# Wide-and-deep recommender forward pass over 26 embedding tables

A Trainium2 kernel in raw Bass, and a series of changes to it. Each change is traced through the code, then its result is given.

With the check's inputs B is 512 in four chunks, LAST is 46 and BLOCKS is 49. Embedding rows arrive by gpsimd gathers and by single-row DMAs, the tensor engine transposes them into two turn banks, the scalar engine copies them to emb_t for the first layer, and the vector engine adds them into emb_sum. Table 12 is instead picked by one-hot matmuls that accumulate in total[0]. Tables 23 and 24 come last, chunk by chunk, interleaved with the two hidden layers, and each output chunk is a sigmoid of the embedding sum, the deep product and the wide term. Every engine runs its own instruction list, and only counting semaphores order the engines and DMAs against each other.

## The inputs

The reference program's inputs, by name, type and shape:

~~~text
r_numerical: float32 [512, 13]
r_cat_features: int32 [26, 512]
L0_rec_tables: float32 [26, 6250, 128]
L0_rec_w_wide: float32 [13, 1]
L0_rec_b_wide: float32 [1]
L0_rec_W1: float32 [3341, 256]
L0_rec_b1: float32 [256]
L0_rec_W2: float32 [256, 128]
L0_rec_b2: float32 [128]
L0_rec_W3: float32 [128, 1]
L0_rec_b3: float32 [1]
~~~

## The kernel

This version passes the check below.

~~~python
from contextlib import ExitStack
import concourse.bass as bass
from concourse import mybir
F32 = mybir.dt.float32
I32 = mybir.dt.int32
U8 = mybir.dt.uint8
ALU = mybir.AluOpType
ACT = mybir.ActivationFunctionType
P = 128
LATE_TABLES = (23, 24)
LATE = len(LATE_TABLES)
SLOTS = 6
BY_SYNC = [(0, 2), (0, 3)]
BY_SCALAR = [(0, 1)]
REGS = 32
ROWS_A_STEP = 4
PICK_TABLE = 12
PICK_RING = 6
PICK_PIECE = 4
W1_CUTS = [0, 2, 8, 17, 26]
def build(nc, num, cat, tables, w_wide, b_wide, W1, b1, W2, b2, W3, b3, out):
    B, NUM = num.shape
    T, V, D = tables.shape
    H1, H2 = W2.shape
    CH = B // P
    KH = H1 // P
    K0 = NUM + 1
    BODY = T - LATE
    TILES = LATE * CH
    ROW = D * 4
    PER = V // P
    REST = V - PER * P
    BLOCKS = PER + 1
    HALF = CH // 2
    HW = HALF * P
    PIECES = PER // PICK_PIECE + 1
    assert 0 < REST <= P and PER % PICK_PIECE == 0
    assert LATE == 2 and B == CH * P and D == P and H2 == P and KH == 2 and T * CH <= P and W1_CUTS[-1] == T
    assert all(t == 0 for t, c in BY_SYNC + BY_SCALAR)
    OTHERS = [t for t in range(1, T) if t not in LATE_TABLES and t != PICK_TABLE]
    PARTS = [(t, q) for t in OTHERS[:-4] for q in range(2)] + [(0, 0)]
    PARTS += [(t, q) for t in OTHERS[-4:-1] for q in range(2)] + [(0, 1)]
    PARTS += [(t, q) for t in OTHERS[-1:] for q in range(2)]
    LAST = len(PARTS)
    assert HALF == 2 and LAST == (BODY - 1) * 2 and PARTS[0][1] == 0 and PARTS[1][1] == 1
    PICK_PARTS = (2, LAST - 8)
    PICK_END = LAST - 7
    def tiles(i):
        t, q = PARTS[i]
        return [(t, q + 2 * j) for j in range(HALF)]
    def blocks(i):
        lo, hi = PICK_PARTS
        return range((i - lo) * BLOCKS // (hi - lo), (i + 1 - lo) * BLOCKS // (hi - lo)) if lo <= i < hi else range(0)
    def rows_apart(t, c):
        return (t, c) in BY_SYNC + BY_SCALAR
    BODY_TILES = [(0, 0)] + [tile for i in range(LAST) for tile in tiles(i) if tile != (0, 0) and not rows_apart(*tile)]
    assert BODY_TILES[1] == (1, 0)
    def part_of(t, c):
        return PARTS.index((t, c % 2))
    def by_pool(i):
        return sum(not rows_apart(t, c) for t, c in tiles(i))
    rows = tables.rearrange("t v d -> (t v) d")
    row_bytes = tables.bitcast(U8).rearrange("t v d -> t (v d)")
    ctx = ExitStack()
    with ctx:
        def sb(name, shape, dt=F32):
            return ctx.enter_context(nc.sbuf_tensor(name, shape, dt))
        def bank(name):
            return ctx.enter_context(nc.psum_tensor(name, [P, 512], F32))
        def sem(name):
            return ctx.enter_context(nc.semaphore(name))
        def chunk(c):
            return slice(c * P, (c + 1) * P)
        def late_turn(n):
            return turn[(LAST + n) % 2][:, 0:P]
        def first_half(k, q):
            return first_layer[k][q][:, 0:HW]
        def first_chunk(k, c):
            return first_layer[k][c % 2][:, chunk(c // 2)]
        def second_chunk(c):
            return first_layer[0][c % 2][:, HW + c // 2 * P:HW + (c // 2 + 1) * P]
        def total_of(c):
            return total[c % 2][:, 0:D]
        def by_halves(ap):
            return ap.rearrange("x (j q p) -> x q j p", j=HALF, q=2)
        def sum_chunk(c):
            return emb_sum[:, c % 2, chunk(c // 2)]
        first_cat = sb("first_cat", [P, 1], I32)
        next_cat = sb("next_cat", [P, 1], I32)
        next_lim = sb("next_lim", [P, 1])
        next_neg = sb("next_neg", [P, 1])
        next_sum = sb("next_sum", [P, 1])
        next_row = sb("next_row", [P, 1], I32)
        first_lim = sb("first_lim", [P, 1])
        first_neg = sb("first_neg", [P, 1])
        first_row = sb("first_row", [P, 1], I32)
        cat_sb = sb("cat_sb", [T * CH, P], I32)
        cat_lim = sb("cat_lim", [T * CH, P])
        cat_neg = sb("cat_neg", [T * CH, P])
        cat_row = sb("cat_row", [T * CH, P])
        cat_byte = sb("cat_byte", [T * CH, P], I32)
        base = sb("base", [P, T, CH], I32)
        row_idx = sb("row_idx", [P, T * CH], I32)
        ident = sb("ident", [P, P])
        w1 = sb("w1", [P, T, H1])
        w1_num = sb("w1_num", [NUM, H1])
        vec_rows = sb("vec_rows", [KH + 2, P])
        vec_cols = sb("vec_cols", [P, KH + 2])
        b1_col, b2_col, w3_col = vec_cols[:, 0:KH], vec_cols[:, KH:KH + 1], vec_cols[:, KH + 1:KH + 2]
        ones = sb("ones", [P, D])
        w3_wide = sb("w3_wide", [P, D])
        w_wide_sb = sb("w_wide_sb", [K0, 1])
        w2 = sb("w2", [P, KH, H2])
        b3_sb = sb("b3_sb", [P, 1])
        table_warm = sb("table_warm", [1, 1])
        num_sb = sb("num_sb", [P, CH, K0])
        num_t = sb("num_t", [K0, B])
        wide = sb("wide", [P, CH])
        emb = sb("emb", [P, T, CH, D])
        emb_t = sb("emb_t", [P, SLOTS, HW])
        emb_sum = sb("emb_sum", [P, 2, HW])
        late_t = sb("late_t", [P, TILES, P])
        h1 = sb("h1", [P, KH, B])
        h2 = sb("h2", [H2, B])
        y = sb("y", [P, CH, D])
        block_rows = sb("block_rows", [P, BLOCKS, D])
        pick_cat = sb("pick_cat", [P, B], I32)
        pick_lim = sb("pick_lim", [P, B])
        pick_neg = sb("pick_neg", [P, B])
        pick_row = sb("pick_row", [P, B])
        row_int = sb("row_int", [P, BLOCKS], I32)
        row_no = sb("row_no", [P, BLOCKS])
        hot = sb("hot", [P, PICK_RING, B])
        pick_t = sb("pick_t", [P, B])
        first_layer = [[bank(f"first_layer{k}_{q}") for q in range(2)] for k in range(KH)]
        turn = [bank(f"turn{i}") for i in range(2)]
        total = [bank(f"total{i}") for i in range(2)]
        idx_bank, num_bank = total
        pick_bank = total[0]
        wide_cols, vec_place = total[0][:, 0:CH], total[1][:, 0:KH + 2]
        first_loaded = sem("first_loaded")
        next_loaded = sem("next_loaded")
        cat_loaded = sem("cat_loaded")
        num_loaded = sem("num_loaded")
        w1_num_loaded = sem("w1_num_loaded")
        small_loaded = sem("small_loaded")
        w1_loaded = [sem(f"w1_loaded{i}") for i in range(len(W1_CUTS) - 1)]
        ident_steps = sem("ident_steps")
        base_ready = sem("base_ready")
        ones_ready = sem("ones_ready")
        vecs_ready = sem("vecs_ready")
        w3_ready = sem("w3_ready")
        first_steps = sem("first_steps")
        next_steps = sem("next_steps")
        cat_steps = sem("cat_steps")
        index_turned = sem("index_turned")
        rows_ready = sem("rows_ready")
        bytes_ready = sem("bytes_ready")
        fetched = {tile: sem(f"fetched{tile[0]}_{tile[1]}") for tile in BY_SYNC + BY_SCALAR}
        pick_cat_loaded = sem("pick_cat_loaded")
        blocks_loaded = [sem(f"blocks_loaded{i}") for i in range(PIECES)]
        row_int_ready = sem("row_int_ready")
        row_no_ready = sem("row_no_ready")
        pick_steps = sem("pick_steps")
        hot_ready = sem("hot_ready")
        hot_used = sem("hot_used")
        pick_copied = sem("pick_copied")
        pick_added = sem("pick_added")
        num_turned = sem("num_turned")
        num_copied = sem("num_copied")
        wide_done = sem("wide_done")
        vecs_turned = sem("vecs_turned")
        wide_ready = sem("wide_ready")
        gathered = [sem(f"gathered{t}_{q}") for t, q in PARTS]
        turned = sem("turned")
        copied = sem("copied")
        added = sem("added")
        used = sem("used")
        late_gathered = [sem(f"late_gathered{n}") for n in range(TILES)]
        late_turned = sem("late_turned")
        late_copied = sem("late_copied")
        late_added = sem("late_added")
        h1_low_done = sem("h1_low_done")
        h1_high_done = sem("h1_high_done")
        h1_low_ready = sem("h1_low_ready")
        h1_high_ready = sem("h1_high_ready")
        h2_done = sem("h2_done")
        h2_ready = sem("h2_ready")
        final_done = sem("final_done")
        y_ready = sem("y_ready")
        stored = sem("stored")
        SMALL = 7
        def load_piece(eng, i):
            lo, hi = i * PICK_PIECE, (i + 1) * PICK_PIECE
            if hi <= PER:
                eng.dma_start(block_rows[:, lo:hi, :],
                              tables[PICK_TABLE, 0:PER * P, :].rearrange("(p j) d -> p j d", j=PER)[:, lo:hi, :]
                              ).then_inc(blocks_loaded[i], 16)
            else:
                eng.dma_start(block_rows[0:REST, PER, :], tables[PICK_TABLE, PER * P:V, :]).then_inc(blocks_loaded[i], 16)
        def load_places(eng, t, c, lo):
            regs = [eng.alloc_register(f"at{c}_{lo + i}") for i in range(REGS)]
            eng.load(regs, cat_byte[t * CH + c:t * CH + c + 1, lo:lo + REGS])
            return regs
        def fetch_row(eng, reg, t, c, b):
            at = eng.snap(reg, donate=True, min_val=0, max_val=(V - 1) * ROW)
            eng.dma_start(emb[b:b + 1, t, c, :].bitcast(U8), row_bytes[t:t + 1, bass.ds(at, ROW)]
                          ).then_inc(fetched[t, c], 16)
        block = ctx.enter_context(nc.Block())
        @block.sync
        def _(sp):
            with nc.allow_non_contiguous_dma(reason="one index for each partition"):
                sp.dma_start(first_cat[:, :], cat[0:1, 0:P].rearrange("a p -> p a")).then_inc(first_loaded, 16)
            for i, loaded in enumerate(w1_loaded):
                lo, hi = W1_CUTS[i], W1_CUTS[i + 1]
                sp.dma_start(w1[:, lo:hi, :], W1[NUM + lo * D:NUM + hi * D, :].rearrange("(t d) n -> d t n", d=D)
                             ).then_inc(loaded, 16)
            sp.wait_ge(bytes_ready, 1)
            for t, c in BY_SYNC:
                for lo in range(0, P, REGS):
                    regs = load_places(sp, t, c, lo)
                    for i in range(REGS):
                        fetch_row(sp, regs[i], t, c, lo + i)
                    del regs
            for c in range(CH):
                sp.wait_ge(y_ready, c + 1)
                sp.dma_start(out[chunk(c), :], y[:, c, :]).then_inc(stored, 16)
            sp.wait_ge(stored, 16 * CH)
        @block.gpsimd
        def _(gp):
            nc.gpsimd.memset(ident[:, :], 0.0).then_inc(ident_steps, 1)
            gp.wait_ge(ident_steps, 1)
            nc.gpsimd.affine_select(out=ident[:, :], in_=ident[:, :], compare_op=ALU.not_equal, fill=1.0,
                                    base=0, pattern=[[-1, P]], channel_multiplier=1).then_inc(ident_steps, 1)
            nc.gpsimd.iota(base[:, :, :], pattern=[[V, T], [0, CH]], base=0,
                           channel_multiplier=0).then_inc(base_ready, 1)
            nc.gpsimd.iota(row_int[:, 0:PER], pattern=[[1, PER]], base=0, channel_multiplier=PER
                           ).then_inc(row_int_ready, 1)
            nc.gpsimd.iota(row_int[:, PER:BLOCKS], pattern=[[1, 1]], base=PER * P, channel_multiplier=1
                           ).then_inc(row_int_ready, 1)
            def gather(t, c, index, landed):
                nc.gpsimd.indirect_dma_start(emb[:, t, c, :], None, rows, bass.IndirectOffsetOnAxis(ap=index, axis=0)
                                             ).then_inc(landed, 16)
            def column(t, c):
                return row_idx[:, t * CH + c:t * CH + c + 1]
            gp.wait_ge(first_steps, 3)
            gather(0, 0, first_row[:, :], gathered[part_of(0, 0)])
            gp.wait_ge(next_steps, 4)
            gather(1, 0, next_row[:, :], gathered[part_of(1, 0)])
            gp.wait_ge(rows_ready, 1)
            for t, c in BODY_TILES[2:]:
                gather(t, c, column(t, c), gathered[part_of(t, c)])
            for n in range(TILES):
                c, g = divmod(n, LATE)
                gather(LATE_TABLES[g], c, column(LATE_TABLES[g], c), late_gathered[n])
        @block.tensor
        def _(pe):
            pe.wait_ge(ident_steps, 2)
            pe.wait_ge(cat_steps, 3)
            nc.tensor.transpose(idx_bank[:, 0:T * CH], cat_row[:, :],
                                ident[0:T * CH, 0:T * CH]).then_inc(index_turned, 1)
            pe.wait_ge(num_loaded, 16)
            pe.wait_ge(ones_ready, 1)
            for c in range(CH):
                mm = nc.tensor.transpose(num_bank[0:K0, chunk(c)], num_sb[:, c, :], ident[:, :])
            mm.then_inc(num_turned, 1)
            pe.wait_ge(num_copied, 1)
            pe.wait_ge(w1_num_loaded, 16)
            for q in range(2):
                cols = by_halves(num_t[0:NUM, :])[:, q, :, :]
                for k in range(KH):
                    nc.tensor.matmul(first_half(k, q), w1_num[:, chunk(k)], cols, start=True, stop=True)
            pe.wait_ge(small_loaded, 16 * SMALL)
            for c in range(CH):
                mm = nc.tensor.matmul(wide_cols[:, c:c + 1], num_t[:, chunk(c)], w_wide_sb[:, :],
                                      start=True, stop=True)
            mm.then_inc(wide_done, 1)
            nc.tensor.transpose(vec_place, vec_rows[:, :],
                                ident[0:KH + 2, 0:KH + 2]).then_inc(vecs_turned, 1)
            def turn_part(i):
                if by_pool(i):
                    pe.wait_ge(gathered[i], 16 * by_pool(i))
                if i >= 2:
                    pe.wait_ge(added, i - 1)
                for j, (t, c) in enumerate(tiles(i)):
                    if (t, c) in fetched:
                        pe.wait_ge(fetched[t, c], 16 * P)
                    mm = nc.tensor.transpose(turn[i % 2][:, chunk(j)], emb[:, t, c, :], ident[:, :])
                mm.then_inc(turned, 1)
            def wait_w1(t, seen=set()):
                part = max(i for i, lo in enumerate(W1_CUTS) if lo <= t)
                if part not in seen:
                    pe.wait_ge(w1_loaded[part], 16)
                    seen.add(part)
            def sum_part(i):
                t, q = PARTS[i]
                wait_w1(t)
                pe.wait_ge(copied, i + 1)
                for k in range(KH):
                    mm = nc.tensor.matmul(first_half(k, q), w1[:, t, chunk(k)], emb_t[:, i % SLOTS, :],
                                          start=False, stop=False, skip_group_check=True)
                mm.then_inc(used, 1)
            def pick_block(j):
                if j % PICK_PIECE == 0:
                    pe.wait_ge(blocks_loaded[j // PICK_PIECE], 16)
                pe.wait_ge(hot_ready, j + 1)
                n = P if j < PER else REST
                mm = nc.tensor.matmul(pick_bank[:, :], block_rows[0:n, j, :], hot[0:n, j % PICK_RING, :],
                                      start=(j == 0), stop=(j == PER))
                mm.then_inc(hot_used, 1)
            def sum_picked():
                pe.wait_ge(pick_copied, 1)
                wait_w1(PICK_TABLE)
                for q in range(2):
                    for k in range(KH):
                        nc.tensor.matmul(first_half(k, q), w1[:, PICK_TABLE, chunk(k)], by_halves(pick_t[:, :])[:, q, :, :],
                                         start=False, stop=False, skip_group_check=True)
            turn_part(0)
            for i in range(LAST):
                if i + 1 < LAST:
                    turn_part(i + 1)
                for j in blocks(i):
                    pick_block(j)
                if i + 1 < LAST:
                    sum_part(i)
                if i == PICK_END:
                    sum_picked()
            def turn_tile(n):
                c, g = divmod(n, LATE)
                pe.wait_ge(late_gathered[n], 16)
                if n < 2:
                    pe.wait_ge(added, LAST - 1 + n)
                else:
                    pe.wait_ge(late_added, n - 1)
                nc.tensor.transpose(late_turn(n), emb[:, LATE_TABLES[g], c, :], ident[:, :]
                                    ).then_inc(late_turned, 1)
            def sum_tile(n):
                c, g = divmod(n, LATE)
                pe.wait_ge(late_copied, n + 1)
                if c >= 2:
                    pe.wait_ge(h2_ready, c - 1)
                for k, done in enumerate([h1_low_done, h1_high_done]):
                    mm = nc.tensor.matmul(first_chunk(k, c), w1[:, LATE_TABLES[g], chunk(k)], late_t[:, n, :],
                                          start=False, stop=False, skip_group_check=True)
                    if g == LATE - 1:
                        mm.then_inc(done, 1)
            def begin_total(c):
                pe.wait_ge(late_added, (c + 1) * LATE)
                if c >= 2:
                    pe.wait_ge(y_ready, c - 1)
                nc.tensor.matmul(total_of(c), sum_chunk(c), ident[:, :], start=True, stop=False, skip_group_check=True)
            def layer2(c):
                for k, ready in enumerate([h1_low_ready, h1_high_ready]):
                    pe.wait_ge(ready, c + 1)
                    mm = nc.tensor.matmul(second_chunk(c), w2[:, k, :], h1[:, k, chunk(c)],
                                          start=False, stop=False, skip_group_check=True)
                mm.then_inc(h2_done, 1)
            def layer3(c):
                pe.wait_ge(h2_ready, c + 1)
                if c == 0:
                    pe.wait_ge(w3_ready, 1)
                nc.tensor.matmul(total_of(c), h2[:, chunk(c)], w3_wide[:, :],
                                 start=False, stop=True, skip_group_check=True).then_inc(final_done, 1)
            for c in range(CH):
                n = c * LATE
                turn_tile(n)
                if c == 0:
                    sum_part(LAST - 1)
                else:
                    sum_tile(n - 1)
                if c >= 2:
                    layer3(c - 2)
                sum_tile(n)
                turn_tile(n + 1)
                if c >= 1:
                    layer2(c - 1)
                if 1 <= c < CH - 1:
                    begin_total(c - 1)
            sum_tile(TILES - 1)
            begin_total(CH - 2)
            layer3(CH - 2)
            layer2(CH - 1)
            begin_total(CH - 1)
            layer3(CH - 1)
        @block.vector
        def _(dve):
            nc.vector.memset(num_sb[:, :, NUM:K0], 1.0).then_inc(ones_ready, 1)
            nc.vector.memset(ones[:, :], 1.0).then_inc(ones_ready, 1)
            dve.wait_ge(first_loaded, 16)
            nc.vector.tensor_scalar(first_lim[:, :], first_cat[:, :], float(-V), float(V - 1), ALU.max, ALU.min
                                    ).then_inc(first_steps, 1)
            nc.vector.tensor_scalar(first_neg[:, :], first_cat[:, :], 0.0, float(V), ALU.is_lt, ALU.mult
                                    ).then_inc(first_steps, 1)
            dve.wait_ge(first_steps, 2)
            nc.vector.tensor_tensor(first_row[:, :], first_neg[:, :], first_lim[:, :], ALU.add
                                    ).then_inc(first_steps, 1)
            dve.wait_ge(cat_loaded, 16)
            nc.vector.tensor_scalar(cat_lim[:, :], cat_sb[:, :], float(-V), float(V - 1), ALU.max, ALU.min
                                    ).then_inc(cat_steps, 1)
            nc.vector.tensor_scalar(cat_neg[:, :], cat_sb[:, :], 0.0, float(V), ALU.is_lt, ALU.mult
                                    ).then_inc(cat_steps, 1)
            dve.wait_ge(cat_steps, 2)
            nc.vector.tensor_tensor(cat_row[:, :], cat_neg[:, :], cat_lim[:, :], ALU.add).then_inc(cat_steps, 1)
            dve.wait_ge(next_loaded, 16)
            nc.vector.tensor_scalar(next_lim[:, :], next_cat[:, :], float(-V), float(V - 1), ALU.max, ALU.min
                                    ).then_inc(next_steps, 1)
            nc.vector.tensor_scalar(next_neg[:, :], next_cat[:, :], 0.0, float(V), ALU.is_lt, ALU.mult
                                    ).then_inc(next_steps, 1)
            dve.wait_ge(next_steps, 2)
            nc.vector.tensor_tensor(next_sum[:, :], next_neg[:, :], next_lim[:, :], ALU.add).then_inc(next_steps, 1)
            dve.wait_ge(next_steps, 3)
            nc.vector.tensor_scalar(next_row[:, :], next_sum[:, :], float(V), None, ALU.add).then_inc(next_steps, 1)
            dve.wait_ge(base_ready, 1)
            dve.wait_ge(index_turned, 1)
            nc.vector.tensor_tensor(row_idx[:, :], idx_bank[:, 0:T * CH], base[:, :, :].rearrange("p t c -> p (t c)"),
                                    ALU.add).then_inc(rows_ready, 1)
            nc.vector.tensor_scalar(cat_byte[:, :], cat_row[:, :], float(ROW), None, ALU.mult).then_inc(bytes_ready, 1)
            dve.wait_ge(num_turned, 1)
            nc.vector.tensor_copy(num_t[:, :], num_bank[0:K0, :]).then_inc(num_copied, 1)
            dve.wait_ge(wide_done, 1)
            dve.wait_ge(small_loaded, 16 * SMALL)
            nc.vector.tensor_scalar(wide[:, :], wide_cols, 0.0, b3_sb[:, 0:1], ALU.max, ALU.add
                                    ).then_inc(wide_ready, 1)
            dve.wait_ge(vecs_turned, 1)
            nc.vector.tensor_copy(vec_cols[:, :], vec_place).then_inc(vecs_ready, 1)
            dve.wait_ge(vecs_ready, 1)
            dve.wait_ge(ones_ready, 2)
            nc.vector.tensor_scalar(w3_wide[:, :], ones[:, :], w3_col, None, ALU.mult).then_inc(w3_ready, 1)
            dve.wait_ge(row_int_ready, 2)
            nc.vector.tensor_copy(row_no[:, :], row_int[:, :]).then_inc(row_no_ready, 1)
            dve.wait_ge(pick_cat_loaded, 16)
            nc.vector.tensor_scalar(pick_lim[:, :], pick_cat[:, :], float(-V), float(V - 1), ALU.max, ALU.min
                                    ).then_inc(pick_steps, 1)
            dve.wait_ge(pick_steps, 1)
            nc.vector.tensor_scalar(pick_neg[:, :], pick_lim[:, :], 0.0, float(V), ALU.is_lt, ALU.mult
                                    ).then_inc(pick_steps, 1)
            dve.wait_ge(pick_steps, 2)
            nc.vector.tensor_tensor(pick_row[:, :], pick_neg[:, :], pick_lim[:, :], ALU.add).then_inc(pick_steps, 1)
            dve.wait_ge(pick_steps, 3)
            dve.wait_ge(row_no_ready, 1)
            def hot_block(j):
                if j >= PICK_RING:
                    dve.wait_ge(hot_used, j - PICK_RING + 1)
                nc.vector.tensor_scalar(hot[:, j % PICK_RING, :], pick_row[:, :], row_no[:, j:j + 1], None, ALU.is_equal
                                        ).then_inc(hot_ready, 1)
            for j in blocks(PICK_PARTS[0]):
                hot_block(j)
            for i, (_, q) in enumerate(PARTS):
                dve.wait_ge(copied, i + 1)
                if i < 2:
                    nc.vector.tensor_copy(emb_sum[:, q, :], turn[i][:, 0:HW]).then_inc(added, 1)
                else:
                    dve.wait_ge(added, i)
                    if i > PICK_END:
                        dve.wait_ge(pick_added, 2)
                    nc.vector.tensor_tensor(emb_sum[:, q, :], turn[i % 2][:, 0:HW], emb_sum[:, q, :], ALU.add
                                            ).then_inc(added, 1)
                if i >= PICK_PARTS[0]:
                    for j in blocks(i + 1):
                        hot_block(j)
                if i == PICK_END:
                    dve.wait_ge(pick_copied, 1)
                    dve.wait_ge(added, i + 1)
                    for q in range(2):
                        sums = emb_sum[:, q, :].rearrange("d (j p) -> d j p", j=HALF)
                        nc.vector.tensor_tensor(sums, by_halves(pick_bank[:, :])[:, q, :, :], sums, ALU.add
                                                ).then_inc(pick_added, 1)
            def relu_h1_high(c):
                dve.wait_ge(h1_high_done, c + 1)
                nc.vector.tensor_scalar(h1[:, 1, chunk(c)], first_chunk(1, c), b1_col[:, 1:2], 0.0,
                                        ALU.add, ALU.max).then_inc(h1_high_ready, 1)
            def relu_h2(c):
                dve.wait_ge(h2_done, c + 1)
                nc.vector.tensor_scalar(h2[:, chunk(c)], second_chunk(c), b2_col, 0.0, ALU.add, ALU.max
                                        ).then_inc(h2_ready, 1)
            def add_tile(n):
                c, g = divmod(n, LATE)
                dve.wait_ge(late_copied, n + 1)
                if n == 0:
                    dve.wait_ge(added, LAST)
                else:
                    dve.wait_ge(late_added, n)
                nc.vector.tensor_tensor(sum_chunk(c), late_turn(n), sum_chunk(c), ALU.add).then_inc(late_added, 1)
            for c in range(CH):
                add_tile(c * LATE)
                if c >= 1:
                    relu_h1_high(c - 1)
                add_tile(c * LATE + 1)
                if c >= 1:
                    relu_h2(c - 1)
            relu_h1_high(CH - 1)
            relu_h2(CH - 1)
        @block.scalar
        def _(act):
            act.dma_start(cat_sb[:, :], cat.rearrange("t (c p) -> (t c) p", p=P)).then_inc(cat_loaded, 16)
            with nc.allow_non_contiguous_dma(reason="one index for each partition"):
                act.dma_start(next_cat[:, :], cat[1:2, 0:P].rearrange("a p -> p a")).then_inc(next_loaded, 16)
            act.wait_ge(ones_ready, 1)
            act.dma_start(num_sb[:, :, 0:NUM], num.rearrange("(c p) k -> p c k", p=P)).then_inc(num_loaded, 16)
            act.dma_start(w1_num[:, :], W1[0:NUM, :]).then_inc(w1_num_loaded, 16)
            act.dma_start(w_wide_sb[0:NUM, :], w_wide).then_inc(small_loaded, 16)
            act.dma_start(w_wide_sb[NUM:K0, :], b_wide.unsqueeze(0)).then_inc(small_loaded, 16)
            act.dma_start(b3_sb[:, :], b3.partition_broadcast(P)).then_inc(small_loaded, 16)
            act.dma_start(vec_rows[0:KH, :], b1.rearrange("(k p) -> k p", p=P)).then_inc(small_loaded, 16)
            act.dma_start(vec_rows[KH:KH + 1, :], b2.unsqueeze(0)).then_inc(small_loaded, 16)
            act.dma_start(vec_rows[KH + 1:KH + 2, :], W3.rearrange("p a -> a p")).then_inc(small_loaded, 16)
            act.dma_start(w2[:, :, :], W2.rearrange("(k p) n -> p k n", p=P)).then_inc(small_loaded, 16)
            act.dma_start(pick_cat[:, :], cat[PICK_TABLE, :].partition_broadcast(P)).then_inc(pick_cat_loaded, 16)
            act.wait_ge(ident_steps, 2)
            nc.scalar.activation(table_warm[:, :], ident[0:1, 0:1], ACT.Sigmoid)
            act.wait_ge(bytes_ready, 1)
            places = [(t, c, b) for t, c in BY_SCALAR for b in range(P)]
            regs = []
            for i in range(LAST):
                act.wait_ge(turned, i + 1)
                if i >= SLOTS:
                    act.wait_ge(used, i - SLOTS + 1)
                nc.scalar.copy(emb_t[:, i % SLOTS, :], turn[i % 2][:, 0:HW]).then_inc(copied, 1)
                if i == PICK_PARTS[1] - 1:
                    act.wait_ge(hot_used, BLOCKS)
                    nc.scalar.copy(pick_t[:, :], pick_bank[:, :]).then_inc(pick_copied, 1)
                if i < PIECES:
                    load_piece(act, i)
                for t, c, b in places[i * ROWS_A_STEP:(i + 1) * ROWS_A_STEP]:
                    if b % REGS == 0:
                        regs = load_places(act, t, c, b)
                    fetch_row(act, regs.pop(0), t, c, b)
            def copy_tile(n):
                act.wait_ge(late_turned, n + 1)
                nc.scalar.copy(late_t[:, n, :], late_turn(n)).then_inc(late_copied, 1)
            def relu_h1_low(c):
                act.wait_ge(h1_low_done, c + 1)
                nc.scalar.activation(h1[:, 0, chunk(c)], first_chunk(0, c), ACT.Relu,
                                     bias=b1_col[:, 0:1]).then_inc(h1_low_ready, 1)
            def squash(c):
                act.wait_ge(final_done, c + 1)
                nc.scalar.activation(y[:, c, :], total_of(c), ACT.Sigmoid,
                                     bias=wide[:, c:c + 1]).then_inc(y_ready, 1)
            act.wait_ge(vecs_ready, 1)
            act.wait_ge(wide_ready, 1)
            for c in range(CH):
                copy_tile(c * LATE)
                if c >= 1:
                    relu_h1_low(c - 1)
                if c >= 3:
                    squash(c - 3)
                copy_tile(c * LATE + 1)
            relu_h1_low(CH - 1)
            for c in range(CH - 3, CH):
                squash(c)
_NAMES = ["r_numerical", "r_cat_features", "L0_rec_tables", "L0_rec_w_wide", "L0_rec_b_wide", "L0_rec_W1",
          "L0_rec_b1", "L0_rec_W2", "L0_rec_b2", "L0_rec_W3", "L0_rec_b3"]
def kernel(**inputs):
    import numpy as np
    import concourse.bacc as bacc
    from concourse import mybir
    from concourse.bass_utils import run_bass_kernel_spmd
    nc = bacc.Bacc("TRN2", target_bir_lowering=False, num_devices=1)
    arrays, args = {}, []
    for name in _NAMES:
        a = np.ascontiguousarray(inputs[name])
        arrays[f"in_{name}"] = a
        args.append(nc.dram_tensor(f"in_{name}", a.shape, mybir.dt.from_np(a.dtype), kind="ExternalInput").ap())
    shape = (inputs["r_numerical"].shape[0], inputs["L0_rec_tables"].shape[2])
    args.append(nc.dram_tensor("out", shape, mybir.dt.float32, kind="ExternalOutput").ap())
    build(nc, *args)
    result = run_bass_kernel_spmd(nc, [arrays], core_ids=[0])
    return result.results[0]["out"]
~~~

## The check

Each version is built for the chip and then run in the instruction-level simulator with its race detector on. The run must end, and the outputs must be finite and agree with the reference within bounds. A version can fail by a data race (a PSUM bank conflict among them), a semaphore race, a deadlock, NaN or inf, wrong values, a read of memory that it has not written, or a refusal by the build. The simulator fills memory that was never written with NaN and refuses most reads of bytes that still belong to an earlier tile.

## Change 1, to the kernel above

~~~diff
--- before.py
+++ after.py
@@ -315,6 +315,14 @@
                     for k in range(KH):
                         nc.tensor.matmul(first_half(k, q), w1[:, PICK_TABLE, chunk(k)], by_halves(pick_t[:, :])[:, q, :, :],
                                          start=False, stop=False, skip_group_check=True)
+            def small_products():
+                pe.wait_ge(small_loaded, 16 * SMALL)
+                for c in range(CH):
+                    mm = nc.tensor.matmul(wide_cols[:, c:c + 1], num_t[:, chunk(c)], w_wide_sb[:, :],
+                                          start=True, stop=True)
+                mm.then_inc(wide_done, 1)
+                nc.tensor.transpose(vec_place, vec_rows[:, :],
+                                    ident[0:KH + 2, 0:KH + 2]).then_inc(vecs_turned, 1)
             turn_part(0)
             for i in range(LAST):
                 if i + 1 < LAST:
@@ -323,6 +331,8 @@
                     pick_block(j)
                 if i + 1 < LAST:
                     sum_part(i)
+                if i == PICK_PARTS[0] - 1:
+                    small_products()
                 if i == PICK_END:
                     sum_picked()
             def turn_tile(n):
~~~

The change adds small_products(), which repeats the wide_cols matmuls and the vec_place transpose after sum_part(1), while the original early copies stay in place. Two things are to be checked: whether the vector engine has finished reading wide_cols and vec_place before the tensor engine writes them again, and whether every wait on wide_done and vecs_turned keeps its meaning when each semaphore is incremented twice.

`small_products()` runs when `i == PICK_PARTS[0] - 1`, that is at `i` equal to 1, after `turn_part(2)` and `sum_part(1)`. `turn_part(2)` holds `pe.wait_ge(added, i - 1)`, a wait for `added` at 1. That increment belongs to the vector engine's copy of part 0 into `emb_sum`. The reads of `wide_cols` and `vec_place` and the line `dve.wait_ge(vecs_ready, 1)` all stand ahead of that copy, and the Trainium skill's page "PSUM — Partial Sum Buffer" states that the VectorE queue is strict FIFO. Both reads are over before total[0] and total[1] are written again. The next writer of total[0], `pick_block(0)`, is on the tensor engine too and begins with `start` true.

`wide_done` and `vecs_turned` each finish at 2, and each is waited for once, at 1. The second increments lie behind `added` at 1, which lies behind both waits on the vector queue, so only the early products release those waits. Nothing waits for 2, and `small_loaded` already stands at 112.

Verdict: it passes the check.

Result: the version passed the check.

## Change 2, to the kernel above

~~~diff
--- before.py
+++ after.py
@@ -206,11 +206,12 @@
             at = eng.snap(reg, donate=True, min_val=0, max_val=(V - 1) * ROW)
             eng.dma_start(emb[b:b + 1, t, c, :].bitcast(U8), row_bytes[t:t + 1, bass.ds(at, ROW)]
                           ).then_inc(fetched[t, c], 16)
-        block = ctx.enter_context(nc.Block())
+        block = ctx.enter_context(nc.Block(no_gpsimd_drain=True))
         @block.sync
         def _(sp):
             with nc.allow_non_contiguous_dma(reason="one index for each partition"):
                 sp.dma_start(first_cat[:, :], cat[0:1, 0:P].rearrange("a p -> p a")).then_inc(first_loaded, 16)
+                sp.dma_start(next_cat[:, :], cat[1:2, 0:P].rearrange("a p -> p a")).then_inc(next_loaded, 16)
             for i, loaded in enumerate(w1_loaded):
                 lo, hi = W1_CUTS[i], W1_CUTS[i + 1]
                 sp.dma_start(w1[:, lo:hi, :], W1[NUM + lo * D:NUM + hi * D, :].rearrange("(t d) n -> d t n", d=D)
~~~

The change builds the block with no_gpsimd_drain=True and adds a load of next_cat on the sync queue, while the scalar queue keeps its own load into the same buffer and semaphore. Two things are to be checked: whether next_loaded at 16 means that next_cat is complete and no DMA still writes it, and whether every gpsimd gather has landed before the kernel ends without the drain.

Two DMAs write all of `next_cat`: the new `sp.dma_start` and the scalar queue's `act.dma_start`. Each adds 16 to `next_loaded`, so it ends at 32. Neither queue waits for anything before its load. The vector engine has one wait, `dve.wait_ge(next_loaded, 16)`, before `next_lim`.

The Trainium skill's page "DMA: Bandwidth & Descriptors" states that only a waited semaphore orders one DMA after another, and that the 16 is made of single steps from engines which finish independently. Sixteen can be eight steps from each load, with other engines' partitions of `next_cat` still unwritten. When one load is complete, the other can still be writing. The two writes of `next_cat` are unordered, and 16 does not mean that the buffer is settled.

The gathers are covered without the drain. `turn_part(i)` waits for `16 * by_pool(i)` on `gathered[i]`, `turn_tile(n)` waits for each of the eight `late_gathered[n]`, and the last output lies behind all of those waits. The version breaks on the two loads of `next_cat`.

Verdict: it fails with a data race.

Result: the version failed with a data race.

~~~text
RaceCondition: Single-core race (core 0)
WRITE(next_cat) without proper synchronization with prior op WRITE(next_cat) that updates next_loaded to 16, but this WRITE only waited on next_loaded >= 0. Both are SDMA packets (numbered per (queue, engine) ring, over the whole run, in the order their producers registered them): prior is packets on HWDGE queue of SP (qSPDynamicHW) engines 0,1,2,3,4,5,6,7,8,9,10,11,12,13,14,15 (#1 on engine 0); current is packets on HWDGE queue of Activation (qActDynamicHW) engines 0,1,2,3,4,5,6,7,8,9,10,11,12,13,14,15 (#1 on engine 0): different DMA queues, and nothing but a waited semaphore orders packets a [cut]
[cut]
~~~

## Change 3, on top of change 1

~~~diff
--- before.py
+++ after.py
@@ -136,8 +136,8 @@
         turn = [bank(f"turn{i}") for i in range(2)]
         total = [bank(f"total{i}") for i in range(2)]
         idx_bank, num_bank = total
-        pick_bank = total[0]
-        wide_cols, vec_place = total[0][:, 0:CH], total[1][:, 0:KH + 2]
+        pick_bank, pick_row = total
+        wide_cols, vec_place = total[0][:, 0:CH], total[0][:, CH:CH + KH + 2]
         first_loaded = sem("first_loaded")
         next_loaded = sem("next_loaded")
         cat_loaded = sem("cat_loaded")
@@ -211,6 +211,7 @@
         def _(sp):
             with nc.allow_non_contiguous_dma(reason="one index for each partition"):
                 sp.dma_start(first_cat[:, :], cat[0:1, 0:P].rearrange("a p -> p a")).then_inc(first_loaded, 16)
+                sp.dma_start(next_cat[:, :], cat[1:2, 0:P].rearrange("a p -> p a")).then_inc(next_loaded, 16)
             for i, loaded in enumerate(w1_loaded):
                 lo, hi = W1_CUTS[i], W1_CUTS[i + 1]
                 sp.dma_start(w1[:, lo:hi, :], W1[NUM + lo * D:NUM + hi * D, :].rearrange("(t d) n -> d t n", d=D)
@@ -222,6 +223,7 @@
                     for i in range(REGS):
                         fetch_row(sp, regs[i], t, c, lo + i)
                     del regs
+            sp.wait_ge(late_gathered[TILES - 1], 16)
             for c in range(CH):
                 sp.wait_ge(y_ready, c + 1)
                 sp.dma_start(out[chunk(c), :], y[:, c, :]).then_inc(stored, 16)
@@ -270,13 +272,6 @@
                 cols = by_halves(num_t[0:NUM, :])[:, q, :, :]
                 for k in range(KH):
                     nc.tensor.matmul(first_half(k, q), w1_num[:, chunk(k)], cols, start=True, stop=True)
-            pe.wait_ge(small_loaded, 16 * SMALL)
-            for c in range(CH):
-                mm = nc.tensor.matmul(wide_cols[:, c:c + 1], num_t[:, chunk(c)], w_wide_sb[:, :],
-                                      start=True, stop=True)
-            mm.then_inc(wide_done, 1)
-            nc.tensor.transpose(vec_place, vec_rows[:, :],
-                                ident[0:KH + 2, 0:KH + 2]).then_inc(vecs_turned, 1)
             def turn_part(i):
                 if by_pool(i):
                     pe.wait_ge(gathered[i], 16 * by_pool(i))
@@ -301,6 +296,8 @@
                                           start=False, stop=False, skip_group_check=True)
                 mm.then_inc(used, 1)
             def pick_block(j):
+                if j == 0:
+                    pe.wait_ge(vecs_ready, 1)
                 if j % PICK_PIECE == 0:
                     pe.wait_ge(blocks_loaded[j // PICK_PIECE], 16)
                 pe.wait_ge(hot_ready, j + 1)
@@ -409,13 +406,13 @@
                                     ).then_inc(cat_steps, 1)
             nc.vector.tensor_scalar(cat_neg[:, :], cat_sb[:, :], 0.0, float(V), ALU.is_lt, ALU.mult
                                     ).then_inc(cat_steps, 1)
-            dve.wait_ge(cat_steps, 2)
-            nc.vector.tensor_tensor(cat_row[:, :], cat_neg[:, :], cat_lim[:, :], ALU.add).then_inc(cat_steps, 1)
             dve.wait_ge(next_loaded, 16)
             nc.vector.tensor_scalar(next_lim[:, :], next_cat[:, :], float(-V), float(V - 1), ALU.max, ALU.min
                                     ).then_inc(next_steps, 1)
             nc.vector.tensor_scalar(next_neg[:, :], next_cat[:, :], 0.0, float(V), ALU.is_lt, ALU.mult
                                     ).then_inc(next_steps, 1)
+            dve.wait_ge(cat_steps, 2)
+            nc.vector.tensor_tensor(cat_row[:, :], cat_neg[:, :], cat_lim[:, :], ALU.add).then_inc(cat_steps, 1)
             dve.wait_ge(next_steps, 2)
             nc.vector.tensor_tensor(next_sum[:, :], next_neg[:, :], next_lim[:, :], ALU.add).then_inc(next_steps, 1)
             dve.wait_ge(next_steps, 3)
@@ -427,15 +424,6 @@
             nc.vector.tensor_scalar(cat_byte[:, :], cat_row[:, :], float(ROW), None, ALU.mult).then_inc(bytes_ready, 1)
             dve.wait_ge(num_turned, 1)
             nc.vector.tensor_copy(num_t[:, :], num_bank[0:K0, :]).then_inc(num_copied, 1)
-            dve.wait_ge(wide_done, 1)
-            dve.wait_ge(small_loaded, 16 * SMALL)
-            nc.vector.tensor_scalar(wide[:, :], wide_cols, 0.0, b3_sb[:, 0:1], ALU.max, ALU.add
-                                    ).then_inc(wide_ready, 1)
-            dve.wait_ge(vecs_turned, 1)
-            nc.vector.tensor_copy(vec_cols[:, :], vec_place).then_inc(vecs_ready, 1)
-            dve.wait_ge(vecs_ready, 1)
-            dve.wait_ge(ones_ready, 2)
-            nc.vector.tensor_scalar(w3_wide[:, :], ones[:, :], w3_col, None, ALU.mult).then_inc(w3_ready, 1)
             dve.wait_ge(row_int_ready, 2)
             nc.vector.tensor_copy(row_no[:, :], row_int[:, :]).then_inc(row_no_ready, 1)
             dve.wait_ge(pick_cat_loaded, 16)
@@ -453,6 +441,16 @@
                     dve.wait_ge(hot_used, j - PICK_RING + 1)
                 nc.vector.tensor_scalar(hot[:, j % PICK_RING, :], pick_row[:, :], row_no[:, j:j + 1], None, ALU.is_equal
                                         ).then_inc(hot_ready, 1)
+            def small_steps():
+                dve.wait_ge(wide_done, 1)
+                dve.wait_ge(vecs_turned, 1)
+                dve.wait_ge(small_loaded, 16 * SMALL)
+                nc.vector.tensor_scalar(wide[:, :], wide_cols, 0.0, b3_sb[:, 0:1], ALU.max, ALU.add
+                                        ).then_inc(wide_ready, 1)
+                nc.vector.tensor_copy(vec_cols[:, :], vec_place).then_inc(vecs_ready, 1)
+                dve.wait_ge(vecs_ready, 1)
+                dve.wait_ge(ones_ready, 2)
+                nc.vector.tensor_scalar(w3_wide[:, :], ones[:, :], w3_col, None, ALU.mult).then_inc(w3_ready, 1)
             for j in blocks(PICK_PARTS[0]):
                 hot_block(j)
             for i, (_, q) in enumerate(PARTS):
@@ -465,6 +463,8 @@
                         dve.wait_ge(pick_added, 2)
                     nc.vector.tensor_tensor(emb_sum[:, q, :], turn[i % 2][:, 0:HW], emb_sum[:, q, :], ALU.add
                                             ).then_inc(added, 1)
+                if i == PICK_PARTS[0] - 1:
+                    small_steps()
                 if i >= PICK_PARTS[0]:
                     for j in blocks(i + 1):
                         hot_block(j)
@@ -503,8 +503,6 @@
         @block.scalar
         def _(act):
             act.dma_start(cat_sb[:, :], cat.rearrange("t (c p) -> (t c) p", p=P)).then_inc(cat_loaded, 16)
-            with nc.allow_non_contiguous_dma(reason="one index for each partition"):
-                act.dma_start(next_cat[:, :], cat[1:2, 0:P].rearrange("a p -> p a")).then_inc(next_loaded, 16)
             act.wait_ge(ones_ready, 1)
             act.dma_start(num_sb[:, :, 0:NUM], num.rearrange("(c p) k -> p c k", p=P)).then_inc(num_loaded, 16)
             act.dma_start(w1_num[:, :], W1[0:NUM, :]).then_inc(w1_num_loaded, 16)
~~~

The change moves pick_row into total[1] and vec_place into total[0], leaves the small products only after sum_part(1), adds small_steps(), and shifts next_cat's load to sync. Two things are to be checked: whether pick_block(0) writes total[0] only after wide_cols and vec_place have been read, and whether the tensor engine leaves total[1] alone from pick_row's write to the last hot_block.

`wide_cols` is columns 0 to 3 of total[0] and `vec_place` is columns 4 to 7. The tensor engine writes both once, in `small_products()` at `i` equal to 1. `small_steps()` waits for `wide_done` and `vecs_turned`, reads `wide_cols`, then reads `vec_place` and increments `vecs_ready`. `pick_block(0)`, at `i` equal to 2, holds `pe.wait_ge(vecs_ready, 1)`, and the vector queue is FIFO, so both reads precede its write. No circle forms: `small_products()` lies behind `copied` at 2 and `added` at 1, neither of which needs `small_steps()`.

`pick_bank, pick_row = total` rebinds `pick_row` to total[1] after the SBUF allocation. The number transposes wrote total[1] earlier. The vector engine waited for `num_turned` and copied them out before it writes `pick_row`. The small products now stay in total[0]. The last `hot_block` is issued in vector iteration 36. The next tensor write to total[1] is `begin_total(1)`, which waits for `late_added` at 4, and every `add_tile` follows the part loop. `next_cat` has one writer, the sync queue.

Verdict: it passes the check.

Result: the version passed the check.

## Change 4, on top of change 1

~~~diff
--- before.py
+++ after.py
@@ -341,7 +341,7 @@
                 if n < 2:
                     pe.wait_ge(added, LAST - 1 + n)
                 else:
-                    pe.wait_ge(late_added, n - 1)
+                    pe.wait_ge(late_copied, n - 1)
                 nc.tensor.transpose(late_turn(n), emb[:, LATE_TABLES[g], c, :], ident[:, :]
                                     ).then_inc(late_turned, 1)
             def sum_tile(n):
~~~

The change makes turn_tile(n), for n of 2 and above, wait for late_copied at n - 1 where it waited for late_added at n - 1. Two things are to be checked: whether add_tile(n - 2) has finished reading its turn bank before turn_tile(n) overwrites it, and whether begin_total still reads emb_sum only after both late tables of its chunk have been added.

`late_turn(n)` is `turn[(LAST + n) % 2]` with LAST 46, so tiles n and n - 2 share a bank. Tile n - 2 has two readers. `copy_tile(n - 2)` on the scalar engine raises `late_copied` to n - 1. `add_tile(n - 2)` on the vector engine waits for exactly that count, then reads the bank and raises `late_added` to n - 1.

Take n equal to 2. `late_copied` at 1 releases `add_tile(0)`, which reads turn[0]. The same count now releases `turn_tile(2)`, which transposes table 23 of chunk 1 into turn[0]. The tensor engine's newest wait on vector work is `added` at 46, in `turn_tile(1)`, and that comes before `add_tile(0)`. The Trainium skill's page "PSUM — Partial Sum Buffer" states that such a write and read in one bank and quadrant collide without arbitration.

`begin_total(c)` still waits for `late_added` at `(c + 1) * LATE`, which is 2 for chunk 0, so both adds precede it. The race on turn[0] at `turn_tile(2)` is met earlier.

Verdict: it fails with a data race.

Result: the version failed with a data race.

~~~text
PsumBankConflict: PSUM bank conflict (core 0): PE WRITE(turn0) and the earlier DVE READ(turn0) both use PSUM bank 4, partitions 0-31, and nothing orders them: the earlier instruction is DVE instruction #120 and engine PE is only synchronized with DVE instructions through #119. Two engines may not access one 2048-byte PSUM bank within the same 32-partition quadrant at the same time, reads included and whether or not their bytes overlap (here partitions 0-127 on DVE and 0-127 on PE): the bank is one single-ported RAM per partition and the hardware does not arbitrate. On trn2 the NEFF runs to completion and NRT reports TRAINIUM_NC_ERROR_TYPE_PSUM_COLLISION (NRT_EXEC_COMPLETED_WITH_ERR, code 1004), a colliding read can return corrupted data and a colliding Activation or DVE write is mostly dropped; measured for every pairing of a PE write, an Activation read or write and a DVE read or write in one block, clean across quadrants and across banks. Order the two with a semaphore wait, or put them on different banks. (neuron-cc's scheduler fences such pairs, in a pass concourse does not run; Tile serializes the accesses to each PSUM bank.)
[cut]
~~~

## Change 5, on top of change 3

~~~diff
--- before.py
+++ after.py
@@ -127,7 +127,6 @@
         pick_cat = sb("pick_cat", [P, B], I32)
         pick_lim = sb("pick_lim", [P, B])
         pick_neg = sb("pick_neg", [P, B])
-        pick_row = sb("pick_row", [P, B])
         row_int = sb("row_int", [P, BLOCKS], I32)
         row_no = sb("row_no", [P, BLOCKS])
         hot = sb("hot", [P, PICK_RING, B])
@@ -296,8 +295,6 @@
                                           start=False, stop=False, skip_group_check=True)
                 mm.then_inc(used, 1)
             def pick_block(j):
-                if j == 0:
-                    pe.wait_ge(vecs_ready, 1)
                 if j % PICK_PIECE == 0:
                     pe.wait_ge(blocks_loaded[j // PICK_PIECE], 16)
                 pe.wait_ge(hot_ready, j + 1)
~~~

The change deletes the SBUF allocation of pick_row and removes the wait for vecs_ready from pick_block(0). Two things are to be checked: whether pick_block(0) is still ordered after small_steps() reads wide_cols and vec_place from total[0], and whether every use of pick_row refers to total[1] rather than to the deleted SBUF buffer.

`pick_block(0)` now waits only for `blocks_loaded[0]` at 16 and `hot_ready` at 1. `PICK_PARTS` is (2, 38) and BLOCKS is 49, so `blocks(2)` is `range(0, 49 // 36)`, block 0 alone. The vector engine issues `hot_block(0)` in `for j in blocks(PICK_PARTS[0])`, ahead of the part loop, while `small_steps()` stands inside that loop at `i` equal to 1. `turn_part(3)`, just before `pick_block(0)` on the tensor queue, waits for `added` at 2, the increment that directly precedes `small_steps()`.

No wait therefore places `pick_block(0)` behind the reads. `small_steps()` waits for `wide_done`, `vecs_turned` and `small_loaded`, all satisfied without `pick_block(0)`. It reads columns 0 to 7 of total[0] while the first one-hot matmul writes all 512 columns of that bank. `wide` and `vec_cols` can take picked values instead.

Every use of `pick_row` follows `pick_bank, pick_row = total`, so each means total[1], and the deleted buffer had no user. The race lies on total[0].

Verdict: it fails with a data race.

Result: the version failed with a data race.

~~~text
PsumBankConflict: PSUM bank conflict (core 0): DVE READ(total0) and the earlier PE WRITE(total0) both use PSUM bank 6, partitions 0-31, and nothing orders them: the earlier instruction is PE instruction #27 and engine DVE is only synchronized with PE instructions through #24. Two engines may not access one 2048-byte PSUM bank within the same 32-partition quadrant at the same time, reads included and whether or not their bytes overlap (here partitions 0-127 on PE and 0-127 on DVE): the bank is one single-ported RAM per partition and the hardware does not arbitrate. On trn2 the NEFF runs to completion and NRT reports TRAINIUM_NC_ERROR_TYPE_PSUM_COLLISION (NRT_EXEC_COMPLETED_WITH_ERR, code 1004), a colliding read can return corrupted data and a colliding Activation or DVE write is mostly dropped; measured for every pairing of a PE write, an Activation read or write and a DVE read or write in one block, clean across quadrants and across banks. Order the two with a semaphore wait, or put them on different banks. (neuron-cc's scheduler fences such pairs, in a pass concourse does not run; Tile serializes the accesses to each PSUM bank.)
[cut]
~~~

## Change 6, on top of change 3

~~~diff
--- before.py
+++ after.py
@@ -127,7 +127,6 @@
         pick_cat = sb("pick_cat", [P, B], I32)
         pick_lim = sb("pick_lim", [P, B])
         pick_neg = sb("pick_neg", [P, B])
-        pick_row = sb("pick_row", [P, B])
         row_int = sb("row_int", [P, BLOCKS], I32)
         row_no = sb("row_no", [P, BLOCKS])
         hot = sb("hot", [P, PICK_RING, B])
@@ -272,6 +271,13 @@
                 cols = by_halves(num_t[0:NUM, :])[:, q, :, :]
                 for k in range(KH):
                     nc.tensor.matmul(first_half(k, q), w1_num[:, chunk(k)], cols, start=True, stop=True)
+            pe.wait_ge(small_loaded, 16 * SMALL)
+            for c in range(CH):
+                mm = nc.tensor.matmul(wide_cols[:, c:c + 1], num_t[:, chunk(c)], w_wide_sb[:, :],
+                                      start=True, stop=True)
+            mm.then_inc(wide_done, 1)
+            nc.tensor.transpose(vec_place, vec_rows[:, :],
+                                ident[0:KH + 2, 0:KH + 2]).then_inc(vecs_turned, 1)
             def turn_part(i):
                 if by_pool(i):
                     pe.wait_ge(gathered[i], 16 * by_pool(i))
@@ -296,8 +302,6 @@
                                           start=False, stop=False, skip_group_check=True)
                 mm.then_inc(used, 1)
             def pick_block(j):
-                if j == 0:
-                    pe.wait_ge(vecs_ready, 1)
                 if j % PICK_PIECE == 0:
                     pe.wait_ge(blocks_loaded[j // PICK_PIECE], 16)
                 pe.wait_ge(hot_ready, j + 1)
~~~

The change issues the wide_cols matmuls and the vec_place transpose early as well as in small_products(), drops pick_block(0)'s wait for vecs_ready, and deletes pick_row's SBUF allocation. Two things are to be checked: whether the waits in small_steps() on wide_done and vecs_turned order its reads against the second writes, and whether pick_block(0) overwrites total[0] only after those reads.

`wide_done` and `vecs_turned` are each incremented twice: before `turn_part(0)`, and in `small_products()` at `i` equal to 1. `small_steps()` runs once and waits for each at 1, which the early products satisfy. Its vector iteration has also waited for `copied` at 2, which reaches back only to `turn_part(1)`. In the other direction, the tensor engine reaches `small_products()` through `added` at 1 and `copied` at 2, and both increments come before `small_steps()`. The second matmuls and the second `vec_place` transpose, all in total[0], can thus run beside the vector read of `wide_cols`. Rewriting equal values is no protection, because colliding reads of a PSUM bank return wrong data.

`pick_block(0)` is a second fault. `hot_block(0)` precedes the part loop, so `hot_ready` at 1 comes before the reads, and `turn_part(3)` waits for `added` at 2, issued just ahead of `small_steps()`. Its write follows `small_products()` in tensor order, so the repeated products meet the read of `wide_cols` first.

Verdict: it fails with a data race.

Result: the version failed with a data race.

~~~text
PsumBankConflict: PSUM bank conflict (core 0): DVE READ(total0) and the earlier PE WRITE(total0) both use PSUM bank 6, partitions 0-31, and nothing orders them: the earlier instruction is PE instruction #29 and engine DVE is only synchronized with PE instructions through #18. Two engines may not access one 2048-byte PSUM bank within the same 32-partition quadrant at the same time, reads included and whether or not their bytes overlap (here partitions 0-127 on PE and 0-127 on DVE): the bank is one single-ported RAM per partition and the hardware does not arbitrate. On trn2 the NEFF runs to completion and NRT reports TRAINIUM_NC_ERROR_TYPE_PSUM_COLLISION (NRT_EXEC_COMPLETED_WITH_ERR, code 1004), a colliding read can return corrupted data and a colliding Activation or DVE write is mostly dropped; measured for every pairing of a PE write, an Activation read or write and a DVE read or write in one block, clean across quadrants and across banks. Order the two with a semaphore wait, or put them on different banks. (neuron-cc's scheduler fences such pairs, in a pass concourse does not run; Tile serializes the accesses to each PSUM bank.)
[cut]
~~~

## Change 7, to the kernel above

~~~diff
--- before.py
+++ after.py
@@ -458,8 +458,10 @@
                 if i >= PICK_PARTS[0]:
                     for j in blocks(i + 1):
                         hot_block(j)
+                if i == PICK_PARTS[1] - 1:
+                    dve.wait_ge(hot_used, BLOCKS)
+                    nc.vector.tensor_copy(pick_t[:, :], pick_bank[:, :]).then_inc(pick_copied, 1)
                 if i == PICK_END:
-                    dve.wait_ge(pick_copied, 1)
                     dve.wait_ge(added, i + 1)
                     for q in range(2):
                         sums = emb_sum[:, q, :].rearrange("d (j p) -> d j p", j=HALF)
@@ -486,9 +488,10 @@
                 if c >= 1:
                     relu_h1_high(c - 1)
                 add_tile(c * LATE + 1)
-                if c >= 1:
+                if 1 <= c < CH - 1:
                     relu_h2(c - 1)
             relu_h1_high(CH - 1)
+            relu_h2(CH - 2)
             relu_h2(CH - 1)
         @block.scalar
         def _(act):
~~~

The change adds a vector-engine copy of pick_bank into pick_t beside the scalar engine's copy, drops the vector wait for pick_copied, and moves relu_h2(CH - 2) after relu_h1_high(CH - 1). Two things are to be checked: whether pick_copied at 1 means that pick_t is complete with no writer left, and whether layer3(CH - 2) can still get its h2_ready count without a circular wait.

`PICK_PARTS[1] - 1` is 37. In iteration 37 the scalar engine raises `copied` to 38, waits for `hot_used` at BLOCKS and copies `pick_bank` into `pick_t`. In its own iteration 37 the vector engine waits for `copied` at 38, then for `hot_used` at BLOCKS, and makes the same copy. The final `pick_block` releases both, and no wait orders either copy behind the other.

Both engines therefore read total[0] together over all 128 partitions. Two engines reading one PSUM bank in the same quadrant collide just as a write and a read do. Both also write `pick_t`, and `pick_copied` ends at 2 while `sum_picked()` waits for 1, so a writer can remain when the matmuls read it. The reads of total[0] clash first, since they feed those writes.

`relu_h2(2)` now follows `relu_h1_high(3)`, which needs `sum_tile(7)`. On the tensor queue `layer2(2)` and `sum_tile(7)` both precede `layer3(2)`, so `h2_ready` reaches 3 without a circle. The version breaks on total[0].

Verdict: it fails with a data race.

Result: the version failed with a data race.

~~~text
PsumBankConflict: PSUM bank conflict (core 0): Activation READ(total0) and the earlier DVE READ(total0) both use PSUM bank 6, partitions 0-31, and nothing orders them: the earlier instruction is DVE instruction #110 and engine Activation is only synchronized with DVE instructions through #108. Two engines may not access one 2048-byte PSUM bank within the same 32-partition quadrant at the same time, reads included and whether or not their bytes overlap (here partitions 0-127 on DVE and 0-127 on Activation): the bank is one single-ported RAM per partition and the hardware does not arbitrate. On trn2 the NEFF runs to completion and NRT reports TRAINIUM_NC_ERROR_TYPE_PSUM_COLLISION (NRT_EXEC_COMPLETED_WITH_ERR, code 1004), a colliding read can return corrupted data and a colliding Activation or DVE write is mostly dropped; measured for every pairing of a PE write, an Activation read or write and a DVE read or write in one block, clean across quadrants and across banks. Order the two with a semaphore wait, or put them on different banks. (neuron-cc's scheduler fences such pairs, in a pass concourse does not run; Tile serializes the accesses to each PSUM bank.)
[cut]
~~~

## Change 8, to the kernel above

~~~diff
--- before.py
+++ after.py
@@ -374,13 +374,9 @@
                 turn_tile(n + 1)
                 if c >= 1:
                     layer2(c - 1)
-                if 1 <= c < CH - 1:
-                    begin_total(c - 1)
             sum_tile(TILES - 1)
-            begin_total(CH - 2)
+            layer2(CH - 1)
             layer3(CH - 2)
-            layer2(CH - 1)
-            begin_total(CH - 1)
             layer3(CH - 1)
         @block.vector
         def _(dve):
@@ -399,13 +395,13 @@
                                     ).then_inc(cat_steps, 1)
             nc.vector.tensor_scalar(cat_neg[:, :], cat_sb[:, :], 0.0, float(V), ALU.is_lt, ALU.mult
                                     ).then_inc(cat_steps, 1)
-            dve.wait_ge(cat_steps, 2)
-            nc.vector.tensor_tensor(cat_row[:, :], cat_neg[:, :], cat_lim[:, :], ALU.add).then_inc(cat_steps, 1)
             dve.wait_ge(next_loaded, 16)
             nc.vector.tensor_scalar(next_lim[:, :], next_cat[:, :], float(-V), float(V - 1), ALU.max, ALU.min
                                     ).then_inc(next_steps, 1)
             nc.vector.tensor_scalar(next_neg[:, :], next_cat[:, :], 0.0, float(V), ALU.is_lt, ALU.mult
                                     ).then_inc(next_steps, 1)
+            dve.wait_ge(cat_steps, 2)
+            nc.vector.tensor_tensor(cat_row[:, :], cat_neg[:, :], cat_lim[:, :], ALU.add).then_inc(cat_steps, 1)
             dve.wait_ge(next_steps, 2)
             nc.vector.tensor_tensor(next_sum[:, :], next_neg[:, :], next_lim[:, :], ALU.add).then_inc(next_steps, 1)
             dve.wait_ge(next_steps, 3)
~~~

The change removes every call of begin_total, puts layer2(CH - 1) before layer3(CH - 2), and computes next_lim and next_neg before cat_row. Two things are to be checked: whether total_of(c) holds the chunk's emb_sum, and nothing else, when layer3(c) accumulates into it with start=False, and whether layer3(c) writes a reused total bank only after squash(c - 2) has read it.

`begin_total(c)` held the only matmul that brings `sum_chunk(c)` into `total_of(c)`, with `start=True`. Without its calls, nothing on the tensor engine reads `emb_sum`. total[0] still holds picked values when `layer3(0)` arrives with `start=False`, and `layer3(2)` later lands on the sums of `layer3(0)`. The outputs lose the embedding sum, but that shows only when they are compared after the run.

`begin_total` also held the tensor engine's only wait on `y_ready`. For total[0] another order remains: `layer3(2)` follows `sum_tile(7)`, which waits for `late_copied` at 8, and `copy_tile(7)` follows `squash(0)` on the scalar queue. For total[1] none does. `layer3(3)` waits for `h2_ready` at 4, which leads through `relu_h2(3)` and `layer2(3)` to `relu_h1_low(3)`. The scalar engine issues `squash(1)` after `relu_h1_low(3)`. So `layer3(3)` can write total[1] while `squash(1)` still reads it, and this race stops the run before any value is compared.

Verdict: it fails with a data race.

Result: the version failed with a data race.

~~~text
PsumBankConflict: PSUM bank conflict (core 0): PE WRITE(total1) and the earlier Activation READ(total1) both use PSUM bank 7, partitions 0-31, and nothing orders them: the earlier instruction is Activation instruction #215 and engine PE is only synchronized with Activation instructions through #214. Two engines may not access one 2048-byte PSUM bank within the same 32-partition quadrant at the same time, reads included and whether or not their bytes overlap (here partitions 0-127 on Activation and 0-127 on PE): the bank is one single-ported RAM per partition and the hardware does not arbitrate. On trn2 the NEFF runs to completion and NRT reports TRAINIUM_NC_ERROR_TYPE_PSUM_COLLISION (NRT_EXEC_COMPLETED_WITH_ERR, code 1004), a colliding read can return corrupted data and a colliding Activation or DVE write is mostly dropped; measured for every pairing of a PE write, an Activation read or write and a DVE read or write in one block, clean across quadrants and across banks. Order the two with a semaphore wait, or put them on different banks. (neuron-cc's scheduler fences such pairs, in a pass concourse does not run; Tile serializes the accesses to each PSUM bank.)
[cut]
~~~
